# A change to a kernel

A Trainium2 kernel in raw Bass. Each change is traced through the code before it is run; then its result is given, and at the end why.

## The inputs

From the reference program:

~~~python
kernel_name = 'mk_flamingo_gated_d1_seqx_r2_6e1307'
~~~

The reference program's inputs, by name, type and shape:

~~~text
x: float32 [4, 1024, 2048]
ctx_4096: float32 [4, 64, 2048]
g_xattn: float32 [1]
g_ffn: float32 [1]
L0_xattn_Wq: float32 [2048, 2048]
L0_xattn_bq: float32 [2048]
L0_xattn_Wk: float32 [2048, 2048]
L0_xattn_bk: float32 [2048]
L0_ffn_Wq: float32 [64, 2048]
L0_ffn_Wr: float32 [48, 64]
L0_ffn_aux_keys: float32 [512, 64]
L0_ffn_aux_values: float32 [512, 2048]
L0_ffn_Wvd: float32 [128, 2048]
L0_ffn_Wvu: float32 [2048, 128]
L0_ffn_Wu1: float32 [512, 2048]
L0_ffn_bu1: float32 [512]
L0_ffn_Wu2: float32 [1, 512]
L0_ffn_bu2: float32 [1]
L0_ffn_gate_w1: float32 []
L0_ffn_gate_bias: float32 []
L0_ffn_log_rel: float32 [512]
~~~

## The kernel

This version passes the check below. Parts that the changes do not touch are left out, as marked.

~~~python
from contextlib import ExitStack
import concourse.bass as bass
from concourse import mybir
P = 128
D = 2048
KC = D // P
BATCH, SEQ, NCTX = 4, 1024, 64
TILES = BATCH * SEQ // P
PAIRS = TILES // 2
CR = BATCH * NCTX
HU = 512
BOT, RDIM, NSLOT, VB, TOPK = 64, 48, 512, 128, 8
QN = 512
QUADS, LANES = 4, 32
WQ_RING = 4
GROUPS = KC // 4
UA = 128
UB = HU - UA
QC = 2 * NCTX
BW = QC + BOT + UA
# ... lines 21 to 34 left out
def f32(ap):
    return ap.bitcast(F32)
def past(engine, sem, n):
    if not (isinstance(n, int) and n <= 0):
        engine.wait_ge(sem, n)
def split_product(pe, out, left, right, start, stop, skip=False):
    (lh, ll), (rh, rl) = left, right
    pe.matmul(out, lh, rh, start=start, stop=False, skip_group_check=skip)
    pe.matmul(out, lh, rl, start=False, stop=False, skip_group_check=skip)
    return pe.matmul(out, ll, rh, start=False, stop=stop, skip_group_check=skip)
def at(t, i):
    return t[:, bass.ds(i, 1), :].rearrange("p o n -> p (o n)")
class Memory:
# ... lines 48 to 51 left out
    def ps(self, name, shape=(P, QN), dt=F32):
        return self.ctx.enter_context(self.nc.psum_tensor(f"{self.tag}_{name}", list(shape), dt))
    def sem(self, name):
        return self.ctx.enter_context(self.nc.semaphore(f"{self.tag}_{name}"))
def transpose_group(pe, bank, src, g, ident, rows=P, spread=False):
    for k in range(4):
        c = 4 * g + k
        part = slice(c, D, KC) if spread else slice(c * P, (c + 1) * P)
        ins = pe.transpose(bank[:, k * rows:(k + 1) * rows], src[0:rows, part], ident[0:rows, 0:rows])
    return ins
def keys_stage(nc, io, scr, keep, m, mem):
    rows, T, ctxT, KT = keep["rows"], keep["T"], keep["ctxT"], keep["KT"]
    ident, ones, bias = keep["ident"], keep["ones"], keep["bias_cols"]
    crow = [keep["cent"][:, r * KC // 2:(r + 1) * KC // 2, :].rearrange("p c n -> p (c n)").bitcast(F32)
            for r in range(2)]
    raw = mem.sb("bias_rows", [2 * KC, P])
    stats = [mem.sb(f"stats{r}", [P, 4, 6]) for r in range(2)]
    mv = [mem.sb(f"mv{r}", [P, 2]) for r in range(2)]
    diag = [mem.sb(f"diag{r}", [P, P]) for r in range(2)]
    kf = [mem.sb(f"key_f32_{u}", [P, CR]) for u in range(2)]
    dot = mem.sb("bq_dot", [P, CR])
    banks = keep["banks"]
    bank, kp, ps_small, ps_row = banks[0:GROUPS], banks[4:6], banks[6], banks[4][:, 0:CR]
    ps_mu, ps_bias = ps_small[:, CR:2 * CR], ps_small[:, 0:2 * KC]
# ... lines 76 to 112 stand in the diff
        pool.wait_ge(ident_zero, 1)
        pool.affine_select(out=ident[:], in_=ident[:], compare_op=ALU.not_equal, fill=1.0, base=0,
                           pattern=[[-1, P]], channel_multiplier=1).then_inc(ident_done, 1)
    def tensor(pe):
        pe.wait_ge(ident_done, 2)
        for n in range(C):
            if n == 0:
                pe.wait_ge(quarters_in, 16 * GROUPS)
            if n == GROUPS:
                pe.wait_ge(rest_in, 16)
            if n >= GROUPS:
                pe.wait_ge(lo_done, n - GROUPS + 1)
            transpose_group(pe, bank[n % GROUPS], crow[n // GROUPS], n % GROUPS, ident,
                            spread=True).then_inc(turned, 1)
        for g in range(GROUPS):
            if g == 0:
# ... lines 129 to 228 stand in the diff
            dve.drain()
# ... lines 230 to 250 stand in the diff
        dve.wait_ge(row_done, 1)
# ... lines 252 to 258 stand in the diff
def load_wq(sp, io, keep, n):
    sp.dma_start(keep["rows"][wq_slot(n)][:], io["Wq"][n * P:(n + 1) * P, :]).then_inc(keep["wq_in"][n % WQ_RING], 16)
def wq_sum(act, keep, n):
    rows = keep["rows"][wq_slot(n)]
    act.wait_ge(keep["wq_in"][n % WQ_RING], 16 * (n // WQ_RING + 1))
    return act.activation(rows[:], rows[:], ACT.Copy, accum_out=keep["wq_sum"][:, n:n + 1])
def wq_negative_mean(dve, keep, n):
    return dve.tensor_scalar(keep["wq_nmean"][:, n:n + 1], keep["wq_sum"][:, n:n + 1], -1.0 / D, None, ALU.mult)
def wq_high(act, keep, n):
    return act.activation(keep["T"][n % 2][0][:].rearrange("p c x -> p (c x)"), keep["rows"][wq_slot(n)][:],
                          ACT.Identity, bias=keep["wq_nmean"][:, n:n + 1])
def wq_low(dve, keep, n):
    hi, lo = (t[:].rearrange("p c x -> p (c x)") for t in keep["T"][n % 2])
    return dve.scalar_tensor_tensor(lo, keep["rows"][wq_slot(n)][:], keep["wq_nmean"][:, n:n + 1], f32(hi),
                                    ALU.add, ALU.subtract)
def score_weights_stage(nc, io, scr, keep, m, keys):
    bank = keep["banks"]
    rows, T, KT, ctxT = keep["rows"], keep["T"], keep["KT"], keep["ctxT"]
    cent = f32(keep["cent"][:])
    out = [keep["cent"][:], keep["mt_low"][:]]
    shifted, summed, cent_hi, cent_lo = m.sem("shifted"), m.sem("summed"), m.sem("cent_hi"), m.sem("cent_lo")
    row_summed, row_mean = m.sem("row_summed"), m.sem("row_mean")
    hi_done, lo_done, used, product = m.sem("hi_done"), m.sem("lo_done"), m.sem("used"), m.sem("product")
    out_hi, out_lo = m.sem("out_hi"), m.sem("out_lo")
    QUARTERS = [slice(4 * h, 4 * h + 4) for h in range(4)]
    CENTRING = (6, 7, 8, 9)
    def sync(sp):
        keys["sync"](sp)
        load_slots(sp, io, keep)
        for n in range(WQ_RING, KC):
            sp.wait_ge(lo_done, n - WQ_RING + 1)
            load_wq(sp, io, keep, n)
        for n in range(FFN_RING):
            sp.wait_ge(lo_done, KC - FFN_RING + n + 1)
            load_ffn(sp, io, rows, keep["ffn_in"], n)
# ... lines 294 to 298 left out
    def gpsimd(pool):
        keys["gpsimd"](pool)
        mean = keep["mu_all"][:].unsqueeze(1).broadcast_to([P, KC, CR])
        pool.wait_ge(keep["mu_done"], 2)
        for k in range(8):
            own = slice(2 * k, 2 * k + 2)
            pool.tensor_tensor(cent[:, own, :], f32(ctxT[0][:, own, :]), mean[:, own, :],
                               ALU.subtract).then_inc(shifted, 1)
        for k in range(8):
            own = slice(2 * k, 2 * k + 2)
            pool.wait_ge(shifted, k + 1)
            pool.tensor_tensor(cent[:, own, :], cent[:, own, :], f32(ctxT[1][:, own, :]),
                               ALU.add).then_inc(summed, 1)
        for h in range(2):
            pool.wait_ge(cent_lo, 2 * h + 2)
            for part in range(2):
                pool.dma_start(scr["cent"][part].rearrange("(p c) n -> p c n", c=KC)[:, 8 * h:8 * h + 8, :],
                               f32(ctxT[part][:, 8 * h:8 * h + 8, :])).then_inc(keep["cent_out"], 16)
    def scalar(act):
        def row_sum(n):
            wq_sum(act, keep, n).then_inc(row_summed, 1)
        def weights_hi(n):
            act.wait_ge(row_mean, n + 1)
            if n == 1:
                act.wait_ge(keep["key_product"], KC)
            if n > 1:
                act.wait_ge(used, n - 1)
            wq_high(act, keep, n).then_inc(hi_done, 1)
        def first_sum(act):
            row_sum(0)
# ... lines 329 to 336 stand in the diff
                row_sum(n + 1)
            weights_hi(n)
            if n == CENTRING[0]:
                act.wait_ge(summed, 8)
                act.wait_ge(keep["key_product"], KC)
            if n in CENTRING:
                own = QUARTERS[n - CENTRING[0]]
                act.activation(ctxT[0][:, own, :], cent[:, own, :], ACT.Copy).then_inc(cent_hi, 1)
        for b in range(KC // 2):
            act.wait_ge(product, b + 1)
            act.activation(out[0][:, 2 * b:2 * b + 2, :], bank[b][:].rearrange("p (c n) -> p c n", c=2),
                           ACT.Copy).then_inc(out_hi, 1)
    def vector(dve):
        def row_mean_of(n):
            dve.wait_ge(row_summed, n + 1)
            wq_negative_mean(dve, keep, n).then_inc(row_mean, 1)
        def weights_lo(n):
            dve.wait_ge(hi_done, n + 1)
            wq_low(dve, keep, n).then_inc(lo_done, 1)
# ... lines 356 to 365 stand in the diff
                row_mean_of(n + 1)
            weights_lo(n)
            if n in CENTRING:
                own = QUARTERS[n - CENTRING[0]]
                dve.wait_ge(cent_hi, n - CENTRING[0] + 1)
                dve.tensor_tensor(ctxT[1][:, own, :], cent[:, own, :], f32(ctxT[0][:, own, :]),
                                  ALU.subtract).then_inc(cent_lo, 1)
        for b in range(KC // 2):
            dve.wait_ge(out_hi, b + 1)
            dve.tensor_tensor(out[1][:, 2 * b:2 * b + 2, :], bank[b][:].rearrange("p (c n) -> p c n", c=2),
                              f32(out[0][:, 2 * b:2 * b + 2, :]), ALU.subtract).then_inc(out_lo, 1)
    def tensor(pe):
        def step(n, u, first=False, last=False):
            hi, lo = T[u]
            pe.wait_ge(lo_done, n + 1)
            for c in range(KC):
                if first and c == 8:
                    pe.wait_ge(keep["key_biased"], KC - 1)
                if first and c == 10:
                    pe.wait_ge(keep["key_biased"], KC)
                if first and c == 12:
                    pe.wait_ge(keep["mu_done"], 2)
                ins = split_product(pe, bank[c // 2][:, (c % 2) * CR:(c % 2 + 1) * CR],
                                    (hi[:, c, :], lo[:, c, :]),
                                    (at(KT[0], n), at(KT[1], n)), first and c % 2 == 0, last, True)
                if last and c % 2 == 1:
                    ins.then_inc(product, 1)
            if not last:
                ins.then_inc(used, 1)
        keys["tensor"](pe)
        step(0, 0, first=True)
        step(1, 1)
        with pe.Fori(1, KC // 2 - 1) as j:
# ... lines 399 to 401 left out
        step(KC - 1, 1, last=True)
# ... lines 403 to 414 left out
def load_ffn(sp, io, rows, sems, n):
    (src, r), u = ffn_jobs(io)[n], ffn_buffer(n)
    if src is None:
        sp.dma_start(rows[u][:].rearrange("p (c v) -> p c v", v=VB),
                     io["Wvu"].rearrange("(c p) v -> p c v", p=P)).then_inc(sems[u], 16)
    else:
        sp.dma_start(rows[u][0:r, :], src).then_inc(sems[u], 16)
def load_slots(sp, io, keep):
    slots_in, done = keep["slots"], keep["slots_in"]
    sp.dma_start(slots_in["wr"], io["Wr"]).then_inc(done, 16)
    sp.dma_start(slots_in["ak"], io["aux_keys"].rearrange("(t p) b -> p t b", p=P)).then_inc(done, 16)
    for half in range(2):
        sp.dma_start(slots_in["logr"][:, half * NSLOT:(half + 1) * NSLOT],
                     io["log_rel"].rearrange("(a n) -> a n", a=1).broadcast_to([2, NSLOT])).then_inc(done, 16)
def slots_memory(keep):
    z = keep["z"][:].rearrange("p t v -> p (t v)")
    att = keep["att"][:].rearrange("p t n -> p (t n)")
    wvu, keys = 2 * NSLOT, 2 * NSLOT + D
    turned_keys = z[:, keys:keys + NSLOT]
    spare = att[:, 2 * NSLOT + 2 * P:TILES * NCTX]
    return {
        "gate2": z[:, 0:NSLOT], "akT8": z[:, NSLOT:2 * NSLOT],
        "wvuT": z[:, wvu:wvu + D].rearrange("p (c n) -> p c n", n=P),
        "akT": turned_keys[0:BOT, :], "rkT": z[0:RDIM, keys + NSLOT:keys + 2 * NSLOT],
        "logr": z[BOT:BOT + 2, keys:keys + 2 * NSLOT],
# ... lines 440 to 444 left out
def ffn_stage(nc, io, scr, keep, m, keys, weights):
    ident, W = keep["ident"], keep["weights"]
    rows, banks = keep["rows"], keep["banks"]
    bw, wu, cT = keep["bw"], keep["wu"], keep["ctxT"]
# ... lines 449 to 453 left out
    bank = banks[0:GROUPS]
    ps_slots, ps_av = banks[4], banks[6]
    ps_gram, ps_wide = keep["ps_gram"], keep["ps_wide"]
    rows_in = keep["ffn_in"]
    late_in, wvu_stored = m.sem("late_in"), m.sem("wvu_stored")
    turned, hi_done, lo_done = m.sem("turned"), m.sem("hi_done"), m.sem("lo_done")
    values, av_out, av_turned, av_kept = m.sem("values"), m.sem("av_out"), m.sem("av_turned"), m.sem("av_kept")
    slot_ps, slot_kept, twice = m.sem("slot_ps"), m.sem("slot_kept"), m.sem("twice")
    slot_hi, out_lo = m.sem("slot_hi"), weights["out_lo"]
    row_summed, centred = m.sem("row_summed"), m.sem("centred")
# ... lines 464 to 470 left out
    def sync(sp):
        for n in range(FFN_RING, len(jobs)):
            sp.wait_ge(turned, GROUPS * (n - FFN_RING + 1))
            load_ffn(sp, io, rows, rows_in, n)
# ... lines 475 to 481 left out
        sp.wait_ge(lo_done, GROUPS * (WVU + 1))
        sp.dma_start(scr["wvu"], wvuT.rearrange("p c n -> p (c n)")).then_inc(wvu_stored, 16)
        for u, load in ((3, load_rows), (2, load_blocks)):
            last = max(n for n in range(len(jobs)) if ffn_buffer(n) == u)
            sp.wait_ge(turned, GROUPS * (last + 1))
            load(sp, io, keep, 0)
    def tensor(pe):
        def turn(n, g):
            if g == 0 and n >= QUERY:
                pe.wait_ge(centred, n - QUERY + 1)
            if g == 0 and n < QUERY:
                pe.wait_ge(rows_in[ffn_buffer(n)], 16 * (n // FFN_RING + 1))
            if n:
                pe.wait_ge(lo_done, GROUPS * (n - 1) + g + 1)
            else:
                pe.wait_ge(out_lo, g + 1)
            transpose_group(pe, bank[g], rows[ffn_buffer(n)], g, ident, jobs[n][0], n >= QUERY).then_inc(turned, 1)
# ... lines 499 to 508 left out
        def query_part(first, last):
            if first == 0:
                pe.wait_ge(lo_done, GROUPS * (HIDDEN + 1))
            for k in range(first, last):
                r, c = divmod(k, KC)
                ins = split_product(pe, ps_gram[r][:, CR:CR + BOT + UA], context(r, c),
                                    (bw[0][:, c, QC:BW], bw[1][:, c, QC:BW]), False, c == KC - 1, True)
                if c == KC - 1:
                    ins.then_inc(keep["gram_done"], 1)
        def hidden_part(r, g):
            if r == 0:
                pe.wait_ge(lo_done, GROUPS * LAST + g + 1)
            for c in group(g):
                ins = split_product(pe, ps_wide[r][:, 0:UB], context(r, c), (wu[0][:, c, :], wu[1][:, c, :]),
                                    c == 0, c == KC - 1, True)
            if g == GROUPS - 1:
                ins.then_inc(keep["cw_product"], 1)
        def value_products(k, g):
            pe.wait_ge(lo_done, GROUPS * (VALUES[k] + 1) + g + 1)
            if k and g == 0:
                pe.wait_ge(av_kept, 1)
            for c in group(g):
                ins = split_product(pe, ps_av[:, 0:2 * P], (wvd[0][:, c, :], wvd[1][:, c, :]),
                                    (part[0][:, c, :], part[1][:, c, :]), c == 0, c == KC - 1, True)
            ins.then_inc(values, 1)
        def turn_values(k):
            pe.wait_ge(av_out, k + 1)
            for t in range(2):
                ins = pe.transpose(ps_av[:, (2 + t) * P:(3 + t) * P], avT[:, t * P:(t + 1) * P], ident[:])
            ins.then_inc(av_turned, 1)
# ... lines 539 to 547 left out
        pe.transpose(ps_slots[0:BOT, 0:RDIM], wr, ident[0:RDIM, 0:RDIM]).then_inc(slot_ps, 1)
# ... lines 549 to 552 left out
        for t in range(4):
            ins = pe.transpose(ps_slots[0:BOT, t * P:(t + 1) * P], ak[:, t, :], ident[:])
        ins.then_inc(slot_ps, 1)
# ... lines 556 to 570 left out
        for t in range(4):
            ins = pe.transpose(ps_slots[:, t * P:(t + 1) * P], ak2[:, t, :], ident[:])
        ins.then_inc(slot_ps, 1)
# ... lines 574 to 595 left out
    def scalar(act):
        def sum_rows(n):
            r = jobs[n][0]
            mine = rows[ffn_buffer(n)][0:r, :]
            act.wait_ge(rows_in[ffn_buffer(n)], 16 * (n // FFN_RING + 1))
            act.activation(mine, mine, ACT.Copy, accum_out=own["sums"][0:r, n:n + 1]).then_inc(row_summed, 1)
# ... lines 602 to 605 left out
        act.activation(ak2[:, :, BOT:2 * BOT], ak, ACT.Copy, scale=0.125).then_inc(twice, 1)
        for n, (r, dst) in enumerate(jobs):
# ... lines 608 to 613 left out
            for g in range(GROUPS):
                act.wait_ge(turned, GROUPS * n + g + 1)
# ... lines 616 to 619 left out
                act.activation(dst[0][:, 4 * g:4 * g + 4, :],
                               bank[g][:, 0:4 * r].rearrange("p (k n) -> p k n", k=4),
                               ACT.Copy).then_inc(hi_done, 1)
            if n == HIDDEN:
# ... lines 624 to 626 left out
                act.activation(rs2[BOT:BOT + 2, :], logr, ACT.Copy).then_inc(slot_hi, 1)
    def vector(dve):
        def centre(n):
# ... lines 630 to 633 left out
            dve.drain()
            dve.tensor_scalar(mine, mine, nmean, None, ALU.add).then_inc(centred, 1)
        dve.memset(q2s[BOT:BOT + 2, :].bitcast(F32), 1.0)
        for n, (r, dst) in enumerate(jobs):
# ... lines 638 to 641 left out
            for g in range(GROUPS):
                turned_group = bank[g][:, 0:4 * r].rearrange("p (k n) -> p k n", k=4)
                if n == WVU:
                    dve.wait_ge(turned, GROUPS * n + g + 1)
                    dve.tensor_copy(wvuT[:, 4 * g:4 * g + 4, :], turned_group).then_inc(lo_done, 1)
                else:
                    dve.wait_ge(hi_done, high_parts(n) + g + 1)
                    dve.tensor_tensor(dst[1][:, 4 * g:4 * g + 4, :], turned_group,
                                      f32(dst[0][:, 4 * g:4 * g + 4, :]), ALU.subtract).then_inc(lo_done, 1)
            if n == 0:
                keys["vector_row"](dve).then_inc(slot_kept, 1)
# ... lines 653 to 686 left out
def load_x(sp, io, rows, sems, t, u):
    sp.dma_start(rows[u][:], io["x"].rearrange("(t p) d -> t p d", p=P)[bass.ds(t, 1)].rearrange("o p d -> p (o d)")
                 ).then_inc(sems[u], 16)
def load_blocks(sp, io, keep, t):
    view = io["x"].rearrange("(t k j) (q f) -> t q j k f", k=P // LANES, j=LANES, q=QUADS)
    for q in range(QUADS):
        sp.dma_start(keep["blocks"][q * LANES:(q + 1) * LANES, :].rearrange("j (k f) -> j k f", f=QN),
                     view[bass.ds(t, 1), q].rearrange("o j k f -> (o j) k f")).then_inc(keep["blocks_in"], 16)
# ... lines 695 to 697 left out
def join_batch_b(sp, scr, done, part, k):
    sp.dma_start(scr["b"][part, :, :, :, k, :],
                 scr[("mt", "cent")[k]][part].rearrange("(p c) (b n) -> p c b n", c=KC, n=NCTX)).then_inc(done, 16)
# ... lines 701 to 709 left out
def context_high(act, keep, done, b):
    hi, raw = keep["ctx_out"]
    act.wait_ge(keep["ctx_in"][b % 2], 32 * (b // 2 + 1))
    act.activation(hi[:, b % 2, :], f32(raw[:, b % 2, :]), ACT.Copy).then_inc(done, 1)
def context_low(engine, keep, high_done, done, b):
    hi, raw = keep["ctx_out"]
    engine.wait_ge(high_done, b + 1)
    engine.tensor_tensor(raw[:, b % 2, :], f32(raw[:, b % 2, :]), f32(hi[:, b % 2, :]),
                         ALU.subtract).then_inc(done, 1)
# ... lines 719 to 724 left out
def prepare_and_token_block(nc, io, scr, keep, keys, weights):
    with ExitStack() as ctx:
# ... lines 727 to 731 left out
        ident = keep["ident"]
# ... lines 733 to 748 left out
        shift = m.sb("mean_shift", [P, 1])
# ... lines 750 to 757 left out
        bank, psA, psB = banks[0:2], banks[2], banks[3:5]
# ... lines 759 to 765 left out
        S = {n: m.sem(n) for n in (
            "gram_scaled", "cw_padded", "cw_scaled", "cw_high", "cw_low", "cw_stored", "cw_in", "joined", "turned", "x_hi",
            "x_lo", "b_sum", "c_sum",
            "row_sum", "mean", "squares", "rstd1", "neg_scores", "exp", "att", "att_turned", "att_hi", "att_lo",
            "var1", "rstd2", "query", "q_turned", "q_hi", "q_lo", "hidden", "routed", "slots",
            "slot_exp", "w_turned", "w_out", "z_sum", "z_out", "square", "inner", "tanh", "hw", "learned",
# ... lines 772 to 831 left out
        def _(pe):
            def b_part(t, u, g):
                pe.wait_ge(S["x_lo"], G * t + g + 1)
                for c in range(4 * g, 4 * g + 4):
                    ins = split_product(pe, psB[u][:, 0:BW], (xT[u][0][:, c, :], xT[u][1][:, c, :]),
# ... lines 837 to 848 left out
            def late_route(t):
# ... lines 850 to 853 left out
                for bank_, n in ((psR, 0), (psS, NSLOT)):
                    pe.matmul(bank_[:], qS[:], rs1[:, n:n + NSLOT], start=True, stop=False)
                    ins = pe.matmul(bank_[:], q2s[0:BOT + 2, :], rs2[:, n:n + NSLOT], start=False, stop=True)
                ins.then_inc(S["routed"], 1)
            def late_turn_w(t):
                pe.wait_ge(S["slot_exp"], t + 1)
                for k in range(4):
                    ins = pe.transpose(psR[:, k * P:(k + 1) * P], ws[:, k * P:(k + 1) * P], ident[:])
                ins.then_inc(S["w_turned"], 1)
            def late_z(t, last=False):
# ... lines 864 to 866 left out
                for k in range(4):
                    ins = pe.matmul(z_ps, wT[:, k * P:(k + 1) * P], av[:, k, :], start=(k == 0), stop=(k == 3))
                ins.then_inc(S["z_sum"], 1)
            def tile(t, u, late=True, late_z_too=True, first=False, second=False, j=None):
# ... lines 871 to 899 left out
                for out, n0, n1 in ((psB[u][:, NCTX:BW], 0, CWN - UB), (psA[:, 0:UB], CWN - UB, CWN)):
                    pe.matmul(out, attS[:], cw1[:, n0:n1], start=False, stop=False, skip_group_check=True)
                    ins = pe.matmul(out, attS[:], cw2[:, n0:n1], start=False, stop=True,
# ... lines 903 to 1089 left out
        def _(dve):
# ... lines 1091 to 1096 left out
            def x_lo(t, u, g):
                dve.wait_ge(S["x_hi"], G * t + g + 1)
                dve.tensor_tensor(xT[u][1][:, 4 * g:4 * g + 4, :], bank[g % 2][:].rearrange("p (k n) -> p k n", k=4),
                                  f32(xT[u][0][:, 4 * g:4 * g + 4, :]), ALU.subtract).then_inc(S["x_lo"], 1)
            def soft_scores(t, u, batch):
# ... lines 1102 to 1104 left out
                dve.drain()
# ... lines 1106 to 1108 left out
                dve.drain()
                dve.tensor_reduce(neg_max[:], neg_s, AX.X, ALU.min).then_inc(S["neg_scores"], 1)
            def soft_att(t, u, first):
                dve.wait_ge(S["exp"], t + 1)
                dve.reciprocal(einv[:], esum[:])
                dve.drain()
# ... lines 1115 to 1119 left out
            def att_lo(t):
                dve.wait_ge(S["att_hi"], t + 1)
                dve.tensor_tensor(attS[NCTX:P, :], att_turned_ps[NCTX:P, :], f32(attS[NCTX:P, :]),
                                  ALU.subtract).then_inc(S["att_lo"], 1)
            def late_stats(t, u, batch, first):
# ... lines 1125 to 1127 left out
                dve.tensor_tensor_reduce(junk, psB[u][:, NCTX:2 * NCTX], att2[u][:, 0:NCTX],
                                         keep["cov_scale"][:, 0:1], mvk[u][:, 1:2],
                                         ALU.mult, ALU.add, st2[u][:, 1:2]).then_inc(S["var1"], 1)
                dve.scalar_tensor_tensor(junk2, att2[u][:, 0:NCTX], 1.0, at(keep["mu_scaled"], batch),
                                         ALU.mult, ALU.mult, accum_out=shift[:])
                dve.drain()
                dve.tensor_tensor(st2[u][:, 0:1], shift[:], mvk[u][:, 0:1], ALU.add)
            def late_scale(t, u):
# ... lines 1136 to 1141 left out
                dve.scalar_tensor_tensor(hid[:, UA:HU], psA[:, 0:UB], st2[u][:, 2:3], keep["bu1"][:, UA:HU], ALU.mult,
                                         ALU.add).then_inc(S["hidden"], 1)
            def late_q_lo(t):
                dve.wait_ge(S["q_hi"], t + 1)
                dve.tensor_tensor(qS[BOT:P, :], q_turned_ps[BOT:P, :], f32(qS[BOT:P, :]),
                                  ALU.subtract).then_inc(S["q_lo"], 1)
            def late_poly(t):
                dve.wait_ge(S["square"], t + 1)
                dve.tensor_scalar(act1, act1, 0.044715, 1.0, ALU.mult, ALU.add).then_inc(S["poly"], 1)
            def late_slots(t):
# ... lines 1152 to 1154 left out
                dve.drain()
                dve.match_replace(picked, top8[:], psR[:], PICKED)
                dve.drain()
                dve.tensor_scalar(picked, picked, PICKED, OUT_OF_RANGE, ALU.is_lt, ALU.mult)
                dve.drain()
                dve.tensor_tensor_reduce(ws, psS[:], picked, 1.0, -3.0e38, ALU.add, ALU.max, wmax[:])
                dve.drain()
# ... lines 1162 to 1167 left out
            def late_z(t):
                dve.wait_ge(S["slot_exp"], t + 1)
                dve.reciprocal(winv[:], wsum[:])
                dve.drain()
# ... lines 1172 to 1174 left out
            def gates():
                def op(f, *args, **kw):
                    ins = f(*args, **kw)
                    dve.drain()
# ... lines 1179 to 1184 left out
                dve.tensor_scalar(v["one_plus"], v["ratio"], 1.0, None, ALU.add).then_inc(S["ready"], 1)
                context_low(dve, keep, keep["ctx_hi"], keep["ctx_lo"], 0)
                dve.drain()
# ... lines 1188 to 1195 left out
                dve.tensor_reduce(rowsum, v["log"], AX.X, ALU.add).then_inc(S["log_summed"], 1)
# ... lines 1197 to 1206 left out
                dve.tensor_scalar(v["u"], v["u"], keep["w1"][:, 0:1], keep["gb"][:, 0:1], ALU.mult,
                                  ALU.add).then_inc(S["squashed"], 1)
                dve.wait_ge(keep["wvu_hi"], 1)
                dve.tensor_tensor(keep["wvu_out"][1], f32(keep["wvu_out"][1]), f32(keep["wvu_out"][0]),
                                  ALU.subtract).then_inc(keep["wvu_lo"], 1)
# ... lines 1212 to 1221 left out
            def tile(t, u, j, late=True, late_z_too=True, last=False, first=False, second=False):
# ... lines 1223 to 1245 left out
                if first:
                    x_lo(t + 1, 1 - u, 0)
                    x_lo(t + 1, 1 - u, 1)
                    dve.drain()
# ... lines 1250 to 1260 left out
            def gram_scale(r):
# ... lines 1262 to 1264 left out
                for k in range(2):
                    own = slice(k * NCTX, (k + 1) * NCTX)
                    ins = dve.tensor_scalar(cw[r][own, 0:NCTX], gram_ps[r][own, r * P + k * NCTX:r * P + (k + 1) * NCTX],
                                            tgx[own, 0:1], 0.5,
                                            ALU.mult, ALU.mult)
                ins.then_inc(S["gram_scaled"], 1)
# ... lines 1271 to 1274 left out
            def context_lo(r):
                dve.wait_ge(S["cw_high"], r + 1)
                dve.tensor_tensor(cw_lo[r], cw[r], f32(cw_hi[r]), ALU.subtract).then_inc(S["cw_low"], 1)
# ... lines 1278 to 1283 left out
            dve.drain()
# ... lines 1285 to 1289 left out
            for g in range(G):
                x_lo(0, 0, g)
                if g < 2:
                    dve.drain()
# ... lines 1294 to 1315 left out
def output_block(nc, io, scr, keep):
    with ExitStack() as ctx:
        m = Memory(nc, ctx, "ob")
        ident = keep["ident"]
# ... lines 1320 to 1328 left out
        stored = [m.sem(f"stored{s}") for s in range(RING)]
        S = {n: m.sem(n) for n in ("scaled", "turned", "hi", "lo", "affine", "summed", "added")}
# ... lines 1331 to 1345 left out
        def _(pe):
            def turn(t, u):
                pe.wait_ge(S["scaled"], t + 1)
                pe.transpose(turn_ps[u][:, 0:P], az[u][:, 0:P], ident[:])
                pe.transpose(turn_ps[u][:, P:2 * P], az[u][:, P:2 * P], ident[:]).then_inc(S["turned"], 1)
            def chunk(t, u, n, b):
# ... lines 1352 to 1356 left out
                split_product(pe, po[n][:], (azT[u][:, P:2 * P], zl[u]), (wvu[0][:, cols], wvu[1][:, cols]),
                              False, True).then_inc(S["summed"], 1)
            pe.wait_ge(keep["wvu_lo"], 1)
            turn(0, 0)
            for t in range(TILES):
                u, b = t % 2, t // PER_BATCH
                pe.wait_ge(S["lo"], t + 1)
                pe.wait_ge(keep["ctx_lo"], b + 1)
                for n in range(4):
                    chunk(t, u, n, b)
                    if n == 1 and t + 1 < TILES:
                        turn(t + 1, 1 - u)
        @block.scalar
        def _(act):
            def hi(t, u):
                act.wait_ge(S["turned"], t + 1)
                act.activation(azT[u], turn_ps[u][:, 0:2 * P], ACT.Copy).then_inc(S["hi"], 1)
            def affine(t, s):
                act.wait_ge(x_in[s], 16 * (t // RING) + 16)
                act.activation(x[s][:], x[s][:], ACT.Identity, bias=keep["f_0"][:, t:t + 1],
# ... lines 1377 to 1393 left out
        def _(dve):
# ... lines 1395 to 1400 left out
            def lo(t, u):
                dve.wait_ge(S["hi"], t + 1)
                dve.tensor_tensor(azT[u][NCTX:P, 0:P], turn_ps[u][NCTX:P, 0:P], f32(azT[u][NCTX:P, 0:P]),
                                  ALU.subtract)
                dve.tensor_tensor(zl[u], turn_ps[u][:, P:2 * P], f32(azT[u][:, P:2 * P]),
                                  ALU.subtract).then_inc(S["lo"], 1)
            def add(t, s, n):
# ... lines 1408 to 1410 left out
                cols = slice(n * QN, (n + 1) * QN)
                dve.tensor_tensor(x[s][:, cols], x[s][:, cols], po[n][:], ALU.add).then_inc(S["added"], 1)
            scale(0, 0)
            lo(0, 0)
            for t in range(TILES):
# ... lines 1416 to 1418 left out
                add(t, s, 0)
                add(t, s, 1)
                if ahead:
                    lo(t + 1, 1 - u)
                add(t, s, 2)
                add(t, s, 3)
# ... lines 1425 to 1427 left out
def gated_cross_attention_and_memory(nc, io):
    scr = {
        "mt": nc.dram_tensor("scratch_mt", [2, D, CR], F32).ap(),
        "cent": nc.dram_tensor("scratch_centred", [2, D, CR], F32).ap(),
        "b": nc.dram_tensor("scratch_b", [2, P, KC, BATCH, 2, NCTX], F32).ap(),
        "cw": nc.dram_tensor("scratch_cw", [2, CR, CWN], F32).ap(),
        "ctx": nc.dram_tensor("scratch_ctx", [CR, D], F32).ap(),
        "wvu": nc.dram_tensor("scratch_wvu", [P, D], F32).ap(),
    }
    with ExitStack() as outer:
        m = Memory(nc, outer, "k")
        keep = {
            "ident": m.sb("ident", [P, P]), "ones": m.sb("ones", [P, P]),
            "mu_all": m.sb("mu_all", [P, CR]), "mu_scaled": m.sb("mu_scaled", [P, BATCH, NCTX]),
# ... lines 1442 to 1444 left out
            "rows": [m.sb(f"rows{u}", [P, D]) for u in range(FFN_RING)],
            "Z": [m.sb(f"turned{i}", [P, KC * CR], F32R) for i in range(2)],
        }
        way_out = m.sb("way_out", [P, 2 * CWN], F32R)
        keep["out_rows"] = keep["rows"][2:] + keep["rows"][:2]
        keep["blocks"], keep["plain"] = keep["rows"][2:]
        keep["cw_hi"] = [way_out[:, r * CWN:(r + 1) * CWN] for r in range(2)]
        keep["ctxT"] = [z[:].rearrange("p (c n) -> p c n", n=CR) for z in keep["Z"]]
        for n in ("tgx", "tgf", "w1", "gb", "bu2", "minus_half", "inv_d", "eps", "cov_scale"):
            keep[n] = m.sb(n, [P, 1])
        for n in ("f_x", "f_0", "f_att", "f_z"):
            keep[n] = m.sb(n, [P, TILES])
        for n in ("ctx_hi", "ctx_lo", "ctx_stored", "cent_out", "b_in", "wvu_in", "wvu_hi", "wvu_lo",
                  "mt_out", "blocks_in", "plain_in", "slots_in", "gram_done", "cw_product"):
            keep[n] = m.sem(n)
        for n, count in (("wq_in", WQ_RING), ("ffn_in", FFN_RING), ("ctx_in", 2),
                         ("out_x_in", OUT_RING)):
            keep[n] = [m.sem(f"{n}{i}") for i in range(count)]
        keep["slots"] = slots_memory(keep)
        stages, outer_banks = Memory(nc, outer, "st"), ExitStack()
        keep["banks"] = [Memory(nc, outer_banks, "tk").ps(f"bank{i}") for i in range(8)]
        with ExitStack() as first:
            m = Memory(nc, first, "a")
            keep["cent"] = m.sb("cent", [P, KC, CR], F32R)
            keep["KT"] = [m.sb("KT0", [P, KC, CR], F32R)]
            keep["T"] = [[m.sb("T00", [P, KC, P], F32R)], []]
            m.sb("filler", [P, KC * (BW + UB) - 2 * KC * CR - KC * P])
            keep["mt_low"] = m.sb("mt_low", [P, KC, CR], F32R)
            keep["KT"].append(m.sb("KT1", [P, KC, CR], F32R))
# ... lines 1474 to 1480 stand in the diff
        with ExitStack() as second:
            own = keep["out_rows"] if "out_rows" in keep else keep["rows"]
            with ExitStack() as late:
                m, slots = Memory(nc, late, "late"), []
                for i in range(2):
                    m.sb(f"below{i}", [P, 3 * D])
                    slots += [m.sb(f"x{2 * i + k}", [P, D]) for k in range(2)]
                    m.sb(f"above{i}", [P, KC * (BW + UB) - 5 * D])
            keep["out_x"] = own[:2] + slots + own[2:]
            m = Memory(nc, second, "b")
            W = keep["weights"] = [m.sb(f"weights{i}", [P, KC * (BW + UB)], F32R) for i in range(2)]
            keep["bw"] = [w[:, 0:KC * BW].rearrange("p (c n) -> p c n", n=BW) for w in W]
            keep["wu"] = [w[:, KC * BW:KC * (BW + UB)].rearrange("p (c n) -> p c n", n=UB) for w in W]
            keep["ctx_out"] = [w[:, 0:2 * D].rearrange("p (b d) -> p b d", d=D) for w in W]
            keep["wvu_out"] = [w[:, 2 * D:3 * D] for w in W]
            with ExitStack() as third:
                m = Memory(nc, third, "c")
                keep["rs1"] = m.sb("slots_hi", [P, 2 * NSLOT], F32R)
# ... lines 1499 to 1502 left out
                prepare_and_token_block(nc, io, scr, keep, keys, weights)
            outer_banks.close()
            output_block(nc, io, scr, keep)
_INS = {"x": "x", "ctx_4096": "ctx", "g_xattn": "g_xattn", "g_ffn": "g_ffn", "L0_xattn_Wq": "Wq",
        "L0_xattn_bq": "bq", "L0_xattn_Wk": "Wk", "L0_xattn_bk": "bk", "L0_ffn_Wq": "fWq", "L0_ffn_Wr": "Wr",
# ... lines 1508 to 1511 left out
_SHAPES = {"x": (BATCH * SEQ, D), "ctx": (CR, D), "g_xattn": (1, 1), "g_ffn": (1, 1), "bu2": (1, 1),
           "gate_w1": (1, 1), "gate_bias": (1, 1), "wu2": (HU,)}
def kernel(**inputs):
# ... lines 1515 to 1519 left out
    arrays, io = {}, {}
    for name, short in _INS.items():
# ... lines 1522 to 1525 left out
        io[short] = nc.dram_tensor(f"in_{short}_dram", a.shape, _mybir.dt.from_np(a.dtype), kind="ExternalInput").ap()
    io["out"] = nc.dram_tensor("out_0_dram", (BATCH * SEQ, D), F32, kind="ExternalOutput").ap()
# ... lines 1528 to 1530 left out
~~~

## The check

Each version is built for the chip and then run in the instruction-level simulator with its race detector on. The run must end, and the outputs must be finite and agree with the reference within bounds. A version can fail by a data race, a semaphore race, a deadlock, NaN or inf, wrong values, a read of memory that it has not written, or a refusal by the build. The simulator fills memory that was never written with NaN and refuses most reads of bytes that still belong to an earlier tile.

## Change 1, to the kernel above

~~~diff
--- before.py
+++ after.py
@@ -76,37 +76,50 @@
     quarters_in, rest_in = m.sem("quarters_in"), m.sem("rest_in")
     small_in, ident_zero, ident_done = m.sem("small_in"), m.sem("ident_zero"), m.sem("ident_done")
     diag_done, mu_ready, bias_turned = m.sem("diag_done"), m.sem("mu_ready"), m.sem("bias_turned")
-    gates_ready = m.sem("gates_ready")
+    gates_ready, bias_kept = m.sem("gates_ready"), m.sem("bias_kept")
     rows_in = [m.sem(f"rows_in{u}") for u in range(2)]
     turned, hi_done, lo_done = m.sem("turned"), m.sem("hi_done"), m.sem("lo_done")
-    product, biased, key_hi = keep["key_product"], keep["key_biased"], m.sem("key_hi")
+    block_turned, block_hi, block_lo = m.sem("block_turned"), m.sem("block_hi"), m.sem("block_lo")
+    product, biased = keep["key_product"], keep["key_biased"]
     dot_done, row_done = m.sem("dot_done"), m.sem("row_done")
     wk = io["Wk"].rearrange("(t p) d -> t p d", p=P)
+    wk_blocks = io["Wk"].rearrange("(t k j) (q f) -> t q j k f", k=P // LANES, j=LANES, q=QUADS)
     C = 2 * GROUPS
+    HALF = KC // 2
     def load(sp, n, u):
         sp.dma_start(rows[u][:], wk[bass.ds(n, 1)].rearrange("o p d -> p (o d)")).then_inc(rows_in[u], 16)
+    def load_key_blocks(sp, n):
+        for q in range(QUADS):
+            sp.dma_start(rows[0][q * LANES:(q + 1) * LANES, :].rearrange("j (k f) -> j k f", f=QN),
+                         wk_blocks[bass.ds(n, 1), q].rearrange("o j k f -> (o j) k f")).then_inc(rows_in[0], 16)
     def sync(sp):
         for g in range(GROUPS):
             sp.dma_start(crow[0][:, g * QN:(g + 1) * QN],
                          io["ctx"][0:P, g * QN:(g + 1) * QN]).then_inc(quarters_in, 16)
         sp.dma_start(crow[1], io["ctx"][P:2 * P, :]).then_inc(rest_in, 16)
         load(sp, 0, 0)
+        load(sp, 1, 1)
         sp.dma_start(raw[0:KC, :], io["bk"].rearrange("(c p) -> c p", p=P)).then_inc(small_in, 16)
         sp.dma_start(raw[KC:2 * KC, :], io["bq"].rearrange("(c p) -> c p", p=P)).then_inc(small_in, 16)
         for dst, src in (("tgx", "g_xattn"), ("tgf", "g_ffn"), ("w1", "gate_w1"), ("gb", "gate_bias"),
                          ("bu2", "bu2")):
             sp.dma_start(keep[dst][:], io[src].broadcast_to([P, 1])).then_inc(small_in, 16)
-        load(sp, 1, 1)
+        sp.wait_ge(turned, C + GROUPS)
+        load_key_blocks(sp, 2)
+        with sp.Fori(1, HALF - 1) as j:
+            sp.wait_ge(turned, C + GROUPS * (j + 1))
+            load(sp, 2 * j + 1, 1)
+            sp.wait_ge(block_turned, GROUPS * j)
+            load_key_blocks(sp, 2 * j + 2)
+        sp.wait_ge(turned, C + GROUPS * HALF)
+        load(sp, KC - 1, 1)
         sp.dma_start(scr["ctx"], io["ctx"]).then_inc(keep["ctx_stored"], 16)
-        with sp.Fori(1, KC // 2) as j:
-            for u in range(2):
-                sp.wait_ge(turned, C + GROUPS * (2 * j + u - 1))
-                load(sp, 2 * j + u, u)
         load_wq(sp, io, keep, 0)
         load_wq(sp, io, keep, 3)
-        for u in range(2):
-            sp.wait_ge(turned, C + GROUPS * (KC + u - 1))
-            load_wq(sp, io, keep, u + 1)
+        sp.wait_ge(block_turned, GROUPS * (HALF - 1))
+        load_wq(sp, io, keep, 1)
+        sp.wait_ge(turned, C + GROUPS * (HALF + 1))
+        load_wq(sp, io, keep, 2)
     def gpsimd(pool):
         pool.memset(ident[:], 0.0).then_inc(ident_zero, 1)
         pool.memset(ones[:], 1.0).then_inc(ident_done, 1)
@@ -129,100 +142,144 @@
                 pe.wait_ge(rows_in[0], 16)
             pe.wait_ge(lo_done, C + g - GROUPS + 1)
             transpose_group(pe, bank[g], rows[0], g, ident, spread=True).then_inc(turned, 1)
-        pe.wait_ge(small_in, 16 * 7)
-        pe.transpose(ps_bias[:, 0:2 * KC], raw[:], ident[0:2 * KC, 0:2 * KC]).then_inc(bias_turned, 1)
-        def body(j, first=False, last=False):
-            for u in range(2):
-                n = 2 * j + u
-                if not first:
-                    pe.wait_ge(biased, n - 1)
-                for g in range(GROUPS):
-                    pe.wait_ge(lo_done, C + GROUPS * n + g + 1)
-                    for c in range(4 * g, 4 * g + 4):
-                        ins = split_product(pe, kp[u][:, 0:CR], (T[u][0][:, c, :], T[u][1][:, c, :]),
-                                            (ctxT[0][:, c, :], ctxT[1][:, c, :]), c == 0, c == KC - 1)
-                    if g == GROUPS - 1:
-                        ins.then_inc(product, 1)
-                    if last and u == 1:
-                        continue
-                    if g == 0:
-                        pe.wait_ge(rows_in[1 - u], 16 * (j + 1 + u))
-                    transpose_group(pe, bank[g], rows[1 - u], g, ident, spread=True).then_inc(turned, 1)
+        def products(n, u, g):
+            for c in range(4 * g, 4 * g + 4):
+                ins = split_product(pe, kp[u][:, 0:CR], (T[u][0][:, c, :], T[u][1][:, c, :]),
+                                    (ctxT[0][:, c, :], ctxT[1][:, c, :]), c == 0, c == KC - 1)
+            if g == GROUPS - 1:
+                ins.then_inc(product, 1)
+        def body(j, first=False):
+            n = 2 * j
+            if not first:
+                pe.wait_ge(biased, n - 1)
+            for g in range(GROUPS):
+                if first:
+                    pe.wait_ge(lo_done, C + g + 1)
+                else:
+                    pe.wait_ge(block_lo, GROUPS * (j - 1) + g + 1)
+                products(n, 0, g)
+                if g == 0:
+                    pe.wait_ge(rows_in[1], 16 * (j + 1))
+                transpose_group(pe, bank[g], rows[1], g, ident, spread=True).then_inc(turned, 1)
+                if first and g == 1:
+                    pe.wait_ge(small_in, 16 * 7)
+                    pe.transpose(ps_bias[:, 0:2 * KC], raw[:], ident[0:2 * KC, 0:2 * KC]).then_inc(bias_turned, 1)
+            if not first:
+                pe.wait_ge(biased, n)
+            for g in range(GROUPS):
+                pe.wait_ge(lo_done, C + GROUPS * (j + 1) + g + 1)
+                products(n + 1, 1, g)
         body(0, first=True)
+        with pe.Fori(1, HALF - 1) as j:
+            body(j)
         pe.wait_ge(diag_done, 2)
         for r in range(2):
             ins = pe.matmul(ps_mu[:, r * P:(r + 1) * P], ones[:], diag[r][:], start=True, stop=True)
         ins.then_inc(mu_ready, 1)
-        with pe.Fori(1, KC // 2 - 1) as j:
-            body(j)
-        body(KC // 2 - 1, last=True)
+        body(HALF - 1)
     def tensor_row(pe):
         pe.wait_ge(dot_done, KC)
         pe.matmul(ps_row, ones[:], dot[:], start=True, stop=True).then_inc(row_done, 1)
     def ctx_part(n, part):
         r, g = n // GROUPS, n % GROUPS
         return ctxT[part][:, 4 * g:4 * g + 4, r * P:(r + 1) * P]
-    def high_part(act, n, u):
-        act.wait_ge(biased, n + 1)
-        act.activation(KT[0][:, bass.ds(n, 1), :].rearrange("p o n -> p (o n)"), kf[u][:],
-                       ACT.Copy).then_inc(key_hi, 1)
+    def key_part(act, n, u):
+        shift = bias[:, bass.ds(n, 1)]
+        act.wait_ge(product, n + 1)
+        act.activation(kf[u][:], kp[u][:, 0:CR], ACT.Identity, bias=shift)
+        act.activation(KT[0][:, bass.ds(n, 1), :].rearrange("p o n -> p (o n)"), kp[u][:, 0:CR],
+                       ACT.Identity, bias=shift).then_inc(biased, 1)
     def low_part(dve, n, u):
-        dve.wait_ge(key_hi, n + 1)
+        dve.drain()
+        dve.wait_ge(biased, n + 1)
         hi = f32(KT[0][:, bass.ds(n, 1), :]).rearrange("p o n -> p (o n)")
         dve.tensor_tensor(KT[1][:, bass.ds(n, 1), :].rearrange("p o n -> p (o n)"), kf[u][:], hi,
-                          ALU.subtract)
+                          ALU.subtract).then_inc(keep["key_low"], 1)
+        dve.scalar_tensor_tensor(dot[:], kf[u][:], bias[:, bass.ds(KC + n, 1)], dot[:],
+                                 ALU.mult, ALU.add).then_inc(dot_done, 1)
     def scalar(act, first_sum):
-        def parts_hi(n, u):
+        def high(n, u, g, count, done):
+            act.wait_ge(count[0], count[1] + g + 1)
+            act.activation(T[u][0][:, 4 * g:4 * g + 4, :], bank[g][:].rearrange("p (k n) -> p k n", k=4),
+                           ACT.Copy).then_inc(done, 1)
+        def rows_hi(n, u, g, j):
+            high(n, u, g, (turned, C + GROUPS * j), hi_done)
+        def blocks_hi(j, g):
+            high(2 * j + 2, 0, g, (block_turned, GROUPS * j), block_hi)
+        def body(j, first=False):
+            if not first:
+                act.wait_ge(keep["key_low"], 2 * j - 2)
+                key_part(act, 2 * j - 1, 1)
             for g in range(GROUPS):
-                act.wait_ge(turned, C + GROUPS * n + g + 1)
-                act.activation(T[u][0][:, 4 * g:4 * g + 4, :],
-                               bank[g][:].rearrange("p (k n) -> p k n", k=4),
-                               ACT.Copy).then_inc(hi_done, 1)
+                rows_hi(2 * j + 1, 1, g, j + 1)
+                if g:
+                    blocks_hi(j, g - 1)
+            if first:
+                act.wait_ge(bias_turned, 1)
+                act.activation(bias[:], ps_bias[:, 0:2 * KC], ACT.Copy).then_inc(bias_kept, 1)
+                act.wait_ge(bias_kept, 1)
+            else:
+                act.wait_ge(keep["key_low"], 2 * j - 1)
+            key_part(act, 2 * j, 0)
+            blocks_hi(j, GROUPS - 1)
         for n in range(C):
             act.wait_ge(turned, n + 1)
             act.activation(ctx_part(n, 0), bank[n % GROUPS][:].rearrange("p (k n) -> p k n", k=4),
                            ACT.Copy).then_inc(hi_done, 1)
-        parts_hi(0, 0)
-        act.wait_ge(small_in, 16 * 7)
+        for g in range(GROUPS):
+            rows_hi(0, 0, g, 0)
+        body(0, first=True)
         act.activation(keep["tgx"][:], keep["tgx"][:], ACT.Tanh).then_inc(gates_ready, 1)
         act.activation(keep["tgf"][:], keep["tgf"][:], ACT.Tanh).then_inc(gates_ready, 1)
-        with act.Fori(0, KC // 2 - 1) as j:
-            for u in range(2):
-                parts_hi(2 * j + u + 1, 1 - u)
-                high_part(act, 2 * j + u, u)
+        with act.Fori(1, HALF - 1) as j:
+            body(j)
+        act.wait_ge(keep["key_low"], KC - 4)
+        key_part(act, KC - 3, 1)
         first_sum(act)
-        parts_hi(KC - 1, 1)
-        high_part(act, KC - 2, 0)
+        for g in range(GROUPS):
+            rows_hi(KC - 1, 1, g, HALF)
+        act.wait_ge(keep["key_low"], KC - 3)
+        key_part(act, KC - 2, 0)
     def scalar_last(act):
-        high_part(act, KC - 1, 1)
+        act.wait_ge(keep["key_low"], KC - 2)
+        key_part(act, KC - 1, 1)
     def vector(dve):
-        def parts_lo(n, u):
+        def lo(u, g):
+            dve.tensor_tensor(T[u][1][:, 4 * g:4 * g + 4, :], bank[g][:].rearrange("p (k n) -> p k n", k=4),
+                              f32(T[u][0][:, 4 * g:4 * g + 4, :]), ALU.subtract).then_inc((block_lo, lo_done)[u], 1)
+        def rows_lo(j, g):
+            dve.wait_ge(hi_done, C + GROUPS * (j + 1) + g + 1)
+            lo(1, g)
+        def blocks_lo(j, g):
+            dve.wait_ge(block_hi, GROUPS * j + g + 1)
+            lo(0, g)
+        def turn(j, g):
+            dve.drain()
+            if g == 0:
+                dve.wait_ge(rows_in[0], 16 + 16 * QUADS * (j + 1))
+            dve.transpose(bank[g][:].rearrange("p (c k j) -> p c k j", c=4, j=LANES),
+                          rows[0][:].rearrange("p (k i c) -> p c k i", k=P // LANES, c=KC)[:, 4 * g:4 * g + 4]
+                          ).then_inc(block_turned, 1)
+        def body(j, first=False):
+            if not first:
+                low_part(dve, 2 * j - 1, 1)
             for g in range(GROUPS):
-                dve.wait_ge(hi_done, C + GROUPS * n + g + 1)
-                dve.tensor_tensor(T[u][1][:, 4 * g:4 * g + 4, :],
-                                  bank[g][:].rearrange("p (k n) -> p k n", k=4),
-                                  f32(T[u][0][:, 4 * g:4 * g + 4, :]), ALU.subtract).then_inc(lo_done, 1)
-        def add_bias(n, u):
-            dve.wait_ge(product, n + 1)
-            dve.tensor_scalar(kf[u][:], kp[u][:, 0:CR], bias[:, bass.ds(n, 1)], None,
-                              ALU.add).then_inc(biased, 1)
-            dve.drain()
-            dve.scalar_tensor_tensor(dot[:], kf[u][:], bias[:, bass.ds(KC + n, 1)], dot[:],
-                                     ALU.mult, ALU.add).then_inc(dot_done, 1)
-        def body(j, last=False):
-            for u in range(2):
-                if not (last and u == 1):
-                    parts_lo(2 * j + u + 1, 1 - u)
-                    add_bias(2 * j + u, u)
-                    low_part(dve, 2 * j + u, u)
+                rows_lo(j, g)
+                turn(j, g)
+                if g:
+                    blocks_lo(j, g - 1)
+            low_part(dve, 2 * j, 0)
+            blocks_lo(j, GROUPS - 1)
         dve.memset(dot[:], 0.0)
         for n in range(C):
             dve.wait_ge(hi_done, n + 1)
             dve.tensor_tensor(ctx_part(n, 1), bank[n % GROUPS][:].rearrange("p (k n) -> p k n", k=4),
                               f32(ctx_part(n, 0)), ALU.subtract).then_inc(lo_done, 1)
-        parts_lo(0, 0)
-        dve.wait_ge(bias_turned, 1)
-        dve.tensor_copy(bias[:], ps_bias[:, 0:2 * KC])
+        for g in range(GROUPS):
+            dve.wait_ge(hi_done, C + g + 1)
+            dve.tensor_tensor(T[0][1][:, 4 * g:4 * g + 4, :], bank[g][:].rearrange("p (k n) -> p k n", k=4),
+                              f32(T[0][0][:, 4 * g:4 * g + 4, :]), ALU.subtract).then_inc(lo_done, 1)
+        body(0, first=True)
         for r in range(2):
             for k in range(4):
                 dve.bn_stats(stats[r][:, k, :], crow[r][:, k * QN:(k + 1) * QN])
@@ -230,21 +287,18 @@
             dve.bn_aggr(mv[r][:], stats[r][:])
             dve.drain()
             dve.tensor_scalar(diag[r][:], ident[:], mv[r][:, 0:1], None, ALU.mult).then_inc(diag_done, 1)
-        body(0)
+            body(1 + r)
+        with dve.Fori(3, HALF - 1) as j:
+            body(j)
+        low_part(dve, KC - 3, 1)
+        for g in range(GROUPS):
+            rows_lo(HALF - 1, g)
         dve.wait_ge(mu_ready, 1)
         dve.tensor_copy(keep["mu_all"][:], ps_mu[:, 0:CR]).then_inc(keep["mu_done"], 1)
         dve.wait_ge(gates_ready, 2)
         dve.tensor_scalar(keep["mu_scaled"][:].rearrange("p b n -> p (b n)"), ps_mu[:, 0:CR],
                           keep["tgx"][:, 0:1], None, ALU.mult).then_inc(keep["mu_done"], 1)
-        with dve.Fori(1, KC // 2 - 1) as j:
-            body(j)
-        body(KC // 2 - 1, last=True)
-    def vector_bias(dve):
-        dve.wait_ge(product, KC)
-        dve.tensor_scalar(kf[1][:], kp[1][:, 0:CR], bias[:, KC - 1:KC], None, ALU.add).then_inc(biased, 1)
-        dve.drain()
-        dve.scalar_tensor_tensor(dot[:], kf[1][:], bias[:, 2 * KC - 1:2 * KC], dot[:],
-                                 ALU.mult, ALU.add).then_inc(dot_done, 1)
+        low_part(dve, KC - 2, 0)
     def vector_last(dve):
         low_part(dve, KC - 1, 1)
     def vector_row(dve):
@@ -252,7 +306,7 @@
         return dve.tensor_scalar(keep["bq_rows"][:].rearrange("p b n -> p (b n)"), ps_row,
                           ATT_SCALE, None, ALU.mult)
     return {"sync": sync, "gpsimd": gpsimd, "tensor": tensor, "tensor_row": tensor_row, "scalar": scalar,
-            "scalar_last": scalar_last, "vector": vector, "vector_bias": vector_bias, "vector_last": vector_last,
+            "scalar_last": scalar_last, "vector": vector, "vector_last": vector_last,
             "vector_row": vector_row}
 def wq_slot(n):
     return (2, 0, 1, 3)[n % WQ_RING]
@@ -329,8 +383,8 @@
         keys["scalar"](act, first_sum)
         weights_hi(0)
         row_sum(1)
+        keys["scalar_last"](act)
         weights_hi(1)
-        keys["scalar_last"](act)
         row_sum(2)
         for n in range(2, KC):
             if n + 1 < KC:
@@ -356,10 +410,9 @@
         keys["vector"](dve)
         row_mean_of(0)
         weights_lo(0)
-        keys["vector_bias"](dve)
         row_mean_of(1)
+        keys["vector_last"](dve)
         weights_lo(1)
-        keys["vector_last"](dve)
         row_mean_of(2)
         for n in range(2, KC):
             if n + 1 < KC:
@@ -1474,7 +1527,7 @@
             keep["T"][0].append(m.sb("T01", [P, KC, P], F32R))
             keep["T"][1] += [m.sb(f"T1{i}", [P, KC, P], F32R) for i in range(2)]
             keep["wq_sum"], keep["wq_nmean"] = m.sb("wq_sum", [P, KC]), m.sb("wq_nmean", [P, KC])
-            for n in ("key_product", "key_biased", "mu_done"):
+            for n in ("key_product", "key_biased", "key_low", "mu_done"):
                 keep[n] = stages.sem(n)
             keys = keys_stage(nc, io, scr, keep, Memory(nc, outer, "ky"), m)
             weights = score_weights_stage(nc, io, scr, keep, Memory(nc, outer, "sw"), keys)
~~~

### Trace

1. Hunks in order.
 - Semaphores: `key_hi` goes. `bias_kept`, `block_turned`, `block_hi`, `block_lo` and `keep["key_low"]` arrive.
 - Sync: even Wk tiles from 2 on load as 32-row blocks into `rows[0]`, and odd tiles load into `rows[1]`. Wq loads get new waits.
 - PE: it transposes only tile 0 and the odd tiles. The bias transpose moves into `body(0)`, and the mu matmul moves before `body(7)`.
 - ACT: `key_part` reads `kp[u]` and writes `kf[u]` and `KT[0]`. ACT also copies the bias.
 - DVE: `turn` transposes blocks into `bank[g]`. `low_part` writes `KT[1]` and `dot`.
 - Score stage: `scalar_last` and `vector_last` move up and `vector_bias` goes.

2. Values of the block transpose. `load_key_blocks` puts Wk[128t+32k+j, 512q+f] at partition 32q+j, free 512k+f. The view `p (k i c) -> p c k i` has f = 16i+c. A 32x32 transpose gives bank[32q+i, c, k, j] = Wk[128t+32k+j, 512q+16i+c]. PE with `spread=True` puts element 16p+c at partition p; for p = 32q+i that is 512q+16i+c. The values agree, and columns 32k+j are the rows. Output is 4x4x32 = 512 fp32, one bank. VectorE may write 4-byte data to PSUM, and its transpose works in 32x32 blocks. Legal.

3. Loads (KC=16, C=8, HALF=8). `load_key_blocks(sp, 2)` waits `turned` 12, so tile 0 is transposed. Trip j=1: `turned` 16 means tile 1 is transposed, so 3 loads; `block_turned` 4 means tile 2 is turned, so 4 loads. Trip 6: 32 frees tile 11's slot for 13 (8+4+4*6=36 would be after body(5))?

4. Recount of that: `turned` is 8+4 after tile 0 and 12+4(j+1) after body(j). The wait for load 2j+1 is 8+4(j+1) = 12+4j, the value after body(j-1). For j=1 it is 16 and for j=6 it is 36, after body(5), tile 11. The load of 15 waits 8+32 = 40, after body(6), tile 13. Wq 2 into `rows[1]` waits 8+36 = 44, after body(7), tile 15. Wq 1 into `rows[0]` waits `block_turned` 28, after turn(6). All slots are free when refilled.

5. Load semaphores. Tile 0 gives 16 on `rows_in[0]`, and each block tile gives 64. DVE waits `16 + 16 * QUADS * (j + 1)`: 80 at j=0, 464 at j=6. The next four DMAs issue only after `block_turned` 4j, hence after the full earlier count, so no partial count is mistaken. `rows_in[1]` is waited at 16(j+1): 16 first, 128 last, matching eight loads.

6. Banks 0-3. In body(j), PE writes `bank[g]` after `lo_done` 8+g+1 (first) or `block_lo` 4(j-1)+g+1, which DVE posts after reading the block contents. ACT reads after `turned`, DVE after `hi_done`. `turn(j, g)` follows `rows_lo(j, g)` and a drain on DVE, and `hi_done` proves ACT's read over. `blocks_hi` waits `block_turned` 4j+g+1 and `blocks_lo` waits `block_hi`. No two engines share a bank at once.

7. T buffers. Does `blocks_hi(j, g)` overwrite T[0] while products of tile 2j read it? `turn(j,g)` depends on `turned` in body(j), issued after `products(n, 0, g)`, and matmuls complete in program order. T[1] group g is rewritten after a transpose that follows all of body(j-1)'s second products. Closed.

8. Banks 4 and 5. `body(j)` waits `biased` 2j-1 before kp[0] and `pe.wait_ge(biased, n)` = 2j before kp[1]. Tiles 2j-2 and 2j-1 have then been read by both activations, as the increment is on the second and ACT is FIFO. DVE no longer reads kp.

9. `kf` reuse. `key_low` is on the first instruction of `low_part`, while the later `scalar_tensor_tensor` also reads `kf[u]`. Can ACT overwrite it?
 - key_part(2j): ACT has passed `blocks_hi(j, 2)`, hence turn(j,2), whose drain follows low_part(2j-2) and low_part(2j-1).
 - key_part(2j-1) in body(j): ACT has passed `blocks_hi(j-1, 3)`, hence turn(j-1,3), after low_part(2j-3).
 - key_part(13): covered by turn(6,3), after low_part(11).
 - key_part(14): rows_hi(15,3) needs PE's transpose, which needs `block_lo` 28, posted by blocks_lo(6,3), queued behind low_part(12) on the FIFO DVE.
 - key_part(15): `weights_hi(0)` waits `row_mean` 1, after low_part(13).
 Each case has an ordering chain.

10. Bias. Removed DVE copy: ACT writes `bias` after `bias_turned`, waits `bias_kept` on itself, then reads it. DVE reads it after `biased`. The removed ACT wait on `small_in` before Tanh is carried by `bias_turned`, since PE waits 112 first. Raw is fully loaded. `bias` on ACT takes a [P,1] pointer, and bank 6 is read before `ps_mu` is written, through `biased`.

11. Drains. `dot` is read and written in `low_part`, which opens with `dve.drain()`, covering the memset and the previous product. bn_stats, bn_aggr and diag keep their drains. `dot_done` reaches 16, as `tensor_row` wants.

12. Deadlock by hand. Trip 0: PE products(0) give product 1, ACT key_part(0) gives biased 1, DVE low_part(0), then blocks_hi/lo(0,3) release PE body(1) at g=3. Trip j: ACT key_part(2j-1) needs product 2j (end of PE body(j-1)) and `key_low` 2j-2, which is 0 at j=1 and already met. DVE low_part(2j-1) needs biased 2j, posted first in ACT's body. Last: PE waits `diag_done` 2, posted before DVE body(2). ACT first_sum needs Wq 0, issued by SP before its `block_turned` 28 wait. DVE reaches `mu_ready` after rows_lo(7), while PE posts it before body(7). No cycle.

13. Loop counts: DVE bodies are 0, 1, 2, then 3..6; ACT 0, 1..6; PE 0..7. low_parts are 0..12 in the bodies, then 13, 14 and 15. Each tile occurs once.

14. Score stage. ACT row_sum(1), key_part(15), weights_hi(1); DVE row_mean_of(1), low_part(15), weights_lo(1). key_part(15) needs product 16 and `key_low` 14, neither of which waits on step(0). PE's step(0) waits biased 15 before bank 4, 16 before bank 5, `mu_done` 2 before bank 6. KT[1][15] is written before weights_lo(1), long before step(15). T[0] is rewritten after row_mean 1, which follows rows_lo(7,3) and so products(14).

15. Four more semaphores net against the 256 on the core, of which some are reserved; the total cannot be formed from the printed lines. A dynamic `bias=shift` on ACT is the one builder unknown, and the Trainium skill does not say that a pointer operand may not move.

16. Weighing: no fault found. The riskiest new access is ACT's rewrite of `kf[u]` beside the dot product. `blocks_hi`'s wait on `block_turned`, behind the drain in `turn`, closes it in the loop, and FIFO order behind `block_lo` closes it for tile 14. The forecast is a pass.

Verdict before the run: it passes the check (chance of passing: 82 in 100).

### Result

The version passed the check.

## Why change 1 passed

A near version failed with a data race:

~~~text
RaceCondition: Single-core race (core 0)
READ(a_bq_dot) without proper synchronization with prior op WRITE(a_bq_dot) which is DVE instruction #70, but this READ is only synchronized with DVE instructions through #67.
Prior Instruction I-3892 : DVE TensorScalarPtr out=[dt.float32@a_bq_dot_set:[[256, 128], [1, 256]]] in=[dt.float32@a_key_f32_0_set:[[256, 128], [1, 256]], dt.float32@k_bias_cols_set+20:[[32, 128], [1, 1]], dt.float32@a_bq_dot_set:[[256, 128], [1, 256]]] op0=AluOpType.mult reverse0=False op1=AluOpType.add reverse1=False apply_transpose=False is_tensor_scalar_addr=False is_scalar_tensor_tensor=True is_tensor_tensor_scan=False negate_second_output=False  update:S[ky_dot_done]++1
[cut]
~~~

From that version to this one:

~~~diff
--- before.py
+++ after.py
@@ -191,4 +191,5 @@
                        ACT.Identity, bias=shift).then_inc(biased, 1)
     def low_part(dve, n, u):
+        dve.drain()
         dve.wait_ge(biased, n + 1)
         hi = f32(KT[0][:, bass.ds(n, 1), :]).rearrange("p o n -> p (o n)")
@@ -254,7 +255,7 @@
             lo(0, g)
         def turn(j, g):
+            dve.drain()
             if g == 0:
                 dve.wait_ge(rows_in[0], 16 + 16 * QUADS * (j + 1))
-            dve.drain()
             dve.transpose(bank[g][:].rearrange("p (c k j) -> p c k j", c=4, j=LANES),
                           rows[0][:].rearrange("p (k i c) -> p c k i", k=P // LANES, c=KC)[:, 4 * g:4 * g + 4]
~~~

The easiest place to break is `dot`, a running sum that each `low_part` both reads and writes on DVE. The opening `dve.drain()` in `low_part` keeps it ordered.

In the near version that line is absent. The message names the earlier write: input `k_bias_cols_set+20` is column KC + n with KC = 16, so n = 4, with `a_key_f32_0`. That is `low_part(dve, 2 * j, 0)` of `body(2)`. The unprinted reader is likely `low_part(5, 1)`, opening the first `Fori` trip, j = 3. Between the two stands only `blocks_lo(j, GROUPS - 1)`, then the first subtract of `low_part`; neither drains. The pairs 0 to 1 and 2 to 3 had the `bn_stats` section's drains between them, and an odd-to-even pair inside a body has the drain in `turn`. The later pairs 13 to 14 and 14 to 15 have no `turn` between them. This fits tile 4 being the first reported.

The kernel before the change drained in `add_bias`, just before the same `scalar_tensor_tensor`.

The rule comes from the message: DVE program order does not cover a read after a write. The Trainium skill's VectorE page agrees, and its PSUM page says a drain waits until the engine is idle. The VectorE page also measured that one intervening DVE op removed the stale read, so chip harm in the near version is unclear; not run there.

The trace in hindsight. The forecast was right, and step 11 decided it: "`low_part`, which opens with `dve.drain()`, covering the memset and the previous product". It did not single out the even-to-odd boundary between bodies, where no other drain stands from tile 4 on, nor the pair 13 to 14.

Step 3 is false at "Trip 6: 32 frees tile 11's slot for 13": the wait is 8 + 4 × 7 = 36. Step 4 corrects it.

The other counts hold: 80 and 464 on `rows_in[0]`, 128 on `rows_in[1]`, `block_turned` 28, `turned` 40 and 44, four net semaphores. The pass settles step 15's doubts, the semaphore total and the moving `bias=shift` pointer, for the build and simulator only.

To carry over. When a change moves a DVE accumulation such as `dot` between loop bodies, check every pair of successive updates, across body boundaries too, for a drain, or a semaphore wait that covers the write itself, between the write and the next read.
